# A change to a kernel

A Trainium2 kernel in raw Bass. Each change is traced through the code before it is run; then its result is given, and at the end why.

## The inputs

The reference program's inputs, by name, type and shape:

~~~text
x: float32 [8, 256, 128]
ctx_1024: float32 [8, 256, 128]
g_xattn: float32 [2]
g_ffn: float32 [2]
L0_xattn_Wq: float32 [128, 128]
L0_xattn_Wk: float32 [128, 128]
L0_xattn_Wv: float32 [128, 128]
L0_xattn_lambda_q1: float32 [4]
L0_xattn_lambda_q2: float32 [4]
L0_xattn_lambda_k1: float32 [4]
L0_xattn_lambda_k2: float32 [4]
L0_ffn_gate_w: float32 [128, 8]
L0_ffn_gate_b: float32 [8]
L0_ffn_w1: float32 [8, 128, 512]
L0_ffn_b1: float32 [8, 512]
L0_ffn_w2: float32 [8, 512, 128]
L0_ffn_b2: float32 [8, 128]
L1_xattn_ln_l_w: float32 [128]
L1_xattn_ln_l_b: float32 [128]
L1_xattn_ln_c_w: float32 [128]
L1_xattn_ln_c_b: float32 [128]
L1_xattn_Wq: float32 [128, 1024]
L1_xattn_Wkv: float32 [128, 2048]
L1_xattn_Wo: float32 [1024, 128]
L1_xattn_bo: float32 [128]
L1_ffn_W_lin: float32 [128, 128]
L1_ffn_b_lin: float32 [128]
L1_ffn_gate_w: float32 [8, 128]
L1_ffn_left: float32 [8, 128, 4]
L1_ffn_right: float32 [8, 4, 128]
~~~

## The kernel

This version passes the check below. Parts that the changes do not touch are left out, as marked.

~~~python
from contextlib import ExitStack
from math import exp
import concourse.bass as bass
from concourse import mybir
F32 = mybir.dt.float32
BF16 = mybir.dt.bfloat16
F16 = mybir.dt.float16
F32R = mybir.dt.float32r
ALU = mybir.AluOpType
ACT = mybir.ActivationFunctionType
AX = mybir.AxisListType
P = 128
BATCH, SEQ, DIM = 8, 256, 128
TILES = BATCH * SEQ // P
TPB = SEQ // P
BANK = 512
TPK = BANK // P
CHUNKS = TILES // TPK
EPS = 1e-5
SUBW, HEADS_A, HEADW_A = 4, 16, 8
ROWT, GROUPS = 4, 8
Q_PARTS = (0, 0, 0, 1, 1, 2)
K_PARTS = (0, 1, 2, 0, 1, 0)
PAIRS = len(Q_PARTS)
KROWS = PAIRS * SUBW
MROWS = 2
SLOTS = 3
VPARTS = 3
VCOLS = VPARTS * HEADW_A + 1
LAMBDA_INIT = 0.8
SCALE_A = SUBW ** -0.5
PRING = 8
LAG = 5
A_TILES = ROWT * GROUPS
B_TILES = 2 * GROUPS
QUARTER = 4
HALF = GROUPS // 2
LOADS = 2 * ROWT + 1
COMBINE_LINKS = 7
COMBINE_AT = 8
EXPERTS, CAP, FF = 8, 80, 512
FCH = FF // P
EROWS = EXPERTS * CAP
ECH = EROWS // P
EHALF = EROWS // 2
def lo_on_vector(b, k):
    if isinstance(b, int) and b == BATCH - 1:
        return k % 2 == 1
    return k % 4 == 3
LO_V = sum(lo_on_vector(0, t) for t in range(B_TILES))
LO_G = B_TILES - LO_V
WIDE, HEADS_B, HEADW_B = 1024, 16, 64
PAIRS_B = HEADS_B // 2
SCALE_B = HEADW_B ** -0.5
CLIP = 11.0
RING_B = 4
LAG_B = 2
HEADC_B = HEADW_B + 1
VMID_B, VLOW_B = HEADC_B, HEADC_B + HEADW_B
VCOLS_B = VLOW_B + HEADW_B
AHEAD_B = 2
JOBS_V = 4
V_AT = 2
RING_QK = 4
JOBS_FIRST = [("qk", 0)] + [("v", j) for j in range(JOBS_V)] + [("qk", 1)]
def jobs_with(m, last):
    jobs = [] if last and m + AHEAD_B >= PAIRS_B else [("qk", (m + AHEAD_B) % PAIRS_B, (m + AHEAD_B) // PAIRS_B)]
    if not last and 0 <= m - V_AT < JOBS_V:
        jobs.append(("v", m - V_AT, 1))
    return jobs
JOBS_B = sum(len(jobs_with(m, False)) for m in range(PAIRS_B))
assert JOBS_B % 2 == 0 and len(JOBS_FIRST) % 2 == 0
def job_count(b, m, last=False):
    return b * JOBS_B + (len(JOBS_FIRST) + sum(len(jobs_with(i, last)) for i in range(m)))
def jobs_for_pair(b, m, last=False):
    if m >= AHEAD_B:
        return job_count(b, m - AHEAD_B, last) + 1
    if isinstance(b, int) and b == 0:
        return JOBS_FIRST.index(("qk", m)) + 1
    return job_count(b - 1, PAIRS_B - AHEAD_B + m) + 1
RANK = 4
ER = EXPERTS * RANK
class Chain:
    def __init__(self, eng, sem):
        self.eng, self.sem, self.n, self.base = eng, sem, 0, 0
    def mark(self, ins):
        ins.then_inc(self.sem, 1)
        self.n += 1
    def follow(self):
        self.eng.wait_ge(self.sem, self.base + self.n)
    def link(self, ins):
        self.mark(ins)
        self.follow()
# ... lines 94 to 105 left out
def batch_pairs(eng, step, chain=None, links=0):
    step(0, 0, True, False)
    turns = (BATCH - 2) // 2
    with eng.Fori(0, turns) as i:
        if chain:
            start, chain.base = chain.n, i * (2 * links)
        for j in (1, 2):
            step(i * 2 + j, j % 2, False, False)
    if chain:
        assert chain.n - start == 2 * links
        chain.n, chain.base = start + turns * 2 * links, 0
    step(BATCH - 1, (BATCH - 1) % 2, False, True)
def build(nc, I, out):
    with ExitStack() as ctx:
        def sb(name, shape, dt=F32, scope=ctx):
            return scope.enter_context(nc.sbuf_tensor(name, shape, dt))
        def sem(name):
            return ctx.enter_context(nc.semaphore(name))
        ps = ctx.enter_context(nc.psum_tensor("ps", [P, 8, BANK], F32))
        BANK_A, BANK_B, BANK_O, BANK_M = (0, 1), (2, 4), 6, 7
        ident = sb("ident", [P, P])
# ... lines 127 to 146 left out
        gates = sb("gates", [P, 4])
        tg = sb("tg", [P, 4])
        lam = sb("lam", [P, 1])
        coef = sb("coef", [P, 2])
        wq1 = sb("wq1", [P, WIDE])
        wkv1 = sb("wkv1", [P, 2 * WIDE])
        wo1 = sb("wo1", [P, PAIRS_B, DIM])
        lnf = sb("lnf", [P, 4])
        bo1 = sb("bo1", [P, DIM])
        wl_in, gw_in = sb("wl_in", [P, DIM]), sb("gw_in", [EXPERTS, DIM])
        wlT = sb("wlT", [P, DIM])
        gl = sb("gl", [P, EXPERTS + ER])
        right_b = sb("right_b", [ER + 1, DIM])
        gate_w, gate_b = sb("gate_w", [P, EXPERTS]), sb("gate_b", [P, EXPERTS])
        b1_in, b1T = sb("b1_in", [EXPERTS * FCH, P]), sb("b1T", [P, EXPERTS * FCH])
        b2_in, b2T = sb("b2_in", [EXPERTS, P]), sb("b2T", [P, EXPERTS])
        iota_e = sb("iota_e", [P, TILES, EXPERTS])
        place0 = sb("place0", [P, EXPERTS, TILES])
        keep_sum = sb("keep_sum", [P, EXPERTS, TILES])
        places = sb("places", [P, EROWS], F16)
        place_p = sb("place_p", [P, ECH])
        before = sb("before", [P, P], BF16)
        onesb = sb("onesb", [P, P], BF16)
        onesh = sb("onesh", [P, P], F16)
        attn0, ffn0 = ExitStack(), ExitStack()
# ... lines 172 to 235 left out
        on = [sb(f"on{i}", [P, TPB, 2, HEADW_B], F32, attn1) for i in range(2)]
        oT = [sb(f"oT{i}", [P, PAIRS_B, SEQ], F32, attn1) for i in range(2)]
        ysum = sb("ysum", [P, TPB, DIM], F32, attn1)
        wq_parts = [sb(f"wq_parts{p}", [P, WIDE], F32R, attn1) for p in range(2)]
        wkv_parts = [sb(f"wkv_parts{p}", [P, 2 * WIDE], F32R, attn1) for p in range(2)]
        attn1.close()
        ffn1 = ExitStack()
        xn3 = sb("xn3", [P, TILES, DIM], F32, ffn1)
        xT3 = sb("xT3", [P, TILES, P], F32, ffn1)
        lt = sb("lt", [P, TILES, EXPERTS + ER], F32, ffn1)
        sc = sb("sc", [P, TILES, EXPERTS], F32, ffn1)
        rest = sb("rest", [P, TILES, EXPERTS], F32, ffn1)
        cand = sb("cand", [P, TILES, EXPERTS], F32, ffn1)
        best = sb("best", [P, 2, TILES, EXPERTS], F32, ffn1)
        u16 = sb("u16", [P, TILES], F32, ffn1)
        tw = sb("tw", [P, TILES, ER], F32, ffn1)
        twT = sb("twT", [ER + 1, TILES * P], F32, ffn1)
        base = sb("base", [P, TILES, DIM], F32, ffn1)
        ffn1.close()
        qk_dram = nc.dram_tensor("qk_dram", [2, ROWT, (KROWS + MROWS) * GROUPS, TILES * P], BF16).ap()
        ld_x, ld_c, ld_w, ld_small = sem("ld_x"), sem("ld_c"), sem("ld_w"), sem("ld_small")
        out_stored = sem("out_stored")
        dve_self, act_self, pool_self = sem("dve_self"), sem("act_self"), sem("pool_self")
        consts_ready = sem("consts_ready")
        var_ready, std_ready, xn_ready = sem("var_ready"), sem("std_ready"), sem("xn_ready")
        job_full, job_out = sem("job_full"), sem("job_out")
        qk_split = sem("qk_split")
        qk_first, qk_rest = sem("qk_first"), sem("qk_rest")
        fill_ready, slot_clear = sem("fill_ready"), sem("slot_clear")
# ... lines 265 to 285 left out
        y_full, y_biased, yrow_full, yrow_out, y_split = sem("y_full"), sem("y_biased"), sem("yrow_full"), sem("yrow_out"), sem("y_split")
        moe_full, moe_used = sem("moe_full"), sem("moe_used")
        ld_l1 = sem("ld_l1")
        ones1_ready = sem("ones1_ready")
        ctxT_full, ctxT_out = sem("ctxT_full"), sem("ctxT_out")
        batch_loaded = [sem(f"batch_loaded{i}") for i in range(2)]
        weights_split, tok_high, tok_split = sem("weights_split"), sem("tok_high"), sem("tok_split")
        proj_full, proj_high, proj_used = sem("proj_full"), sem("proj_high"), sem("proj_used")
        v1_mid, v1_split = sem("v1_mid"), sem("v1_split")
        s_full, s_exp, s_clip, s_low = sem("s_full"), sem("s_exp"), sem("s_clip"), sem("s_low")
        o_full, o_norm, oT_full, oT_out = sem("o_full"), sem("o_norm"), sem("oT_full"), sem("oT_out")
        out_full, out_used = sem("out_full"), sem("out_used")
        ld_f1 = sem("ld_f1")
        w1T_full, w1T_out = sem("w1T_full"), sem("w1T_out")
        lt_full, lt_out = sem("lt_full"), sem("lt_out")
        sc_shifted, sc_exp, tw_ready = sem("sc_shifted"), sem("sc_exp"), sem("tw_ready")
        twT_full, twT_out, twT_ones = sem("twT_full"), sem("twT_out"), sem("twT_ones")
        base_full, base_out, base_added = sem("base_full"), sem("base_out"), sem("base_added")
        lin_full, lin_used = sem("lin_full"), sem("lin_used")
        block = ctx.enter_context(nc.Block())
        JOBS = [("w", 0)] + [(what, c) for c in range(CHUNKS) for what in ("cT", "xT", "q", "k", "v")]
        job_at = {job: n for n, job in enumerate(JOBS)}
        def hi_of(k):
            return pexp[k % PRING][:].bitcast(BF16).rearrange("p r n (t two) -> p r n t two", two=2)[:, :, :, :, 1]
        def clip_hi_of(m):
            return pclip[m % RING_B][:].bitcast(BF16).rearrange("p n r (t two) -> p n r t two", two=2)[:, :, :, :, 1]
        def proj_bank(n):
            return ps[:, (5, 7)[n % 2], :]
        def qk_pieces(n, pair):
            bank, slot = proj_bank(n), pair % RING_QK
            rows = [slice(HEADW_B * r, HEADW_B * (r + 1)) for r in range(2)]
            return [([q[rows[r], r, :] for q in q_parts[slot]], bank[rows[r], 0:SEQ]) for r in range(2)] + \
                   [([k[:] for k in k_parts[slot]], bank[:, SEQ:2 * SEQ])]
        def v_piece(par, j, at):
            t, half = divmod(j, 2)
            return v1[par][:, t, 8 * half:8 * half + 8, at:at + HEADW_B]
        def first_tokens(src):
            return src[:, 0:TPB, :].rearrange("p t n -> p (t n)")
        def by_head(bank):
            return bank.rearrange("p (h d) -> p h d", d=HEADW_B)
        def head_bank(k):
            return BANK_B[k % 2]
        @block.sync
        def _(sp):
# ... lines 330 to 341 left out
            sp.dma_start(b1_in[:], I["L0_ffn_b1"].rearrange("e (c f) -> (e c) f", f=P)).then_inc(ld_ffn, 16)
            sp.dma_start(b2_in[:], I["L0_ffn_b2"]).then_inc(ld_ffn, 16)
            sp.dma_start(wq1[:], I["L1_xattn_Wq"]).then_inc(ld_l1, 16)
            sp.dma_start(wkv1[:], I["L1_xattn_Wkv"]).then_inc(ld_l1, 16)
            sp.dma_start(wo1[:], I["L1_xattn_Wo"].rearrange("(m p) d -> p m d", p=P)).then_inc(ld_l1, 16)
            for k, n in enumerate(("ln_l_w", "ln_l_b", "ln_c_w", "ln_c_b")):
                sp.dma_start(lnf[:, k:k + 1], I["L1_xattn_" + n].rearrange("(d o) -> d o", o=1)).then_inc(ld_l1, 16)
            sp.dma_start(bo1[:], I["L1_xattn_bo"].partition_broadcast(P)).then_inc(ld_l1, 16)
            sp.dma_start(wl_in[:], I["L1_ffn_W_lin"]).then_inc(ld_f1, 16)
            sp.dma_start(gw_in[:], I["L1_ffn_gate_w"]).then_inc(ld_f1, 16)
            sp.dma_start(gl[:, EXPERTS:].rearrange("p (e r) -> p e r", r=RANK),
                         I["L1_ffn_left"].rearrange("e d r -> d e r")).then_inc(ld_f1, 16)
            sp.dma_start(right_b[0:ER, :], I["L1_ffn_right"].rearrange("e r o -> (e r) o")).then_inc(ld_f1, 16)
            sp.dma_start(right_b[ER:ER + 1, :], I["L1_ffn_b_lin"].rearrange("(a d) -> a d", a=1)).then_inc(ld_f1, 16)
            sp.wait_ge(fill_ready, 1)
            def store_fill(c, stored):
                for side in range(2):
                    sp.dma_start(qk_dram[side, :, KROWS * GROUPS:, BANK * c:BANK * c + BANK], mfill[:, side, :]).then_inc(stored, 16)
            store_fill(0, qk_first)
            def store_parts(cols, done, stored):
                for side, which in enumerate((Q_PARTS, K_PARTS)):
                    sp.wait_ge(qk_split, 2 * done - 1 + side)
                    for pair, part in enumerate(which):
                        rows = slice(pair * SUBW * GROUPS, (pair + 1) * SUBW * GROUPS)
                        sp.dma_start(qk_dram[side, :, rows, cols], parts[:, side, part, cols]).then_inc(stored, 16)
            store_parts(slice(0, BANK), 1, qk_first)
            sp.wait_ge(qk_first, 16 * 2 * (PAIRS + 1))
            sp.wait_ge(v_split, 1)
            def load_batch(b, s):
                for r in range(ROWT):
                    row = P // ROWT * r
                    for side, dst in enumerate((qaug[s][row:row + KROWS + MROWS, :, :],
                                                kaug[s][row:row + KROWS + MROWS, :, r, :])):
                        sp.dma_start(dst, qk_dram[side, r, :, bass.ds(b * SEQ, SEQ)].rearrange(
                            "(c g) t -> c g t", g=GROUPS)).then_inc(aug_loaded[s], 16)
                sp.dma_start(vbuf[s][:], vp[:, bass.ds(b * TPB, TPB), :, :]).then_inc(aug_loaded[s], 16)
            def m_rows(b, s, half):
                sp.wait_ge(m_copied, b * 2 + half + 1)
                for r in range(ROWT):
                    row = P // ROWT * r + KROWS
                    sp.dma_start(qaug[s][row:row + MROWS, HALF * half:HALF * half + HALF, :],
                                 mT[half][r * MROWS * HALF:(r + 1) * MROWS * HALF, :]).then_inc(m_loaded[s][half], 16)
# ... lines 384 to 408 left out
            def load_tokens(b, par):
                for side, src in enumerate((latT, cT)):
                    sp.dma_start(tok_b[par][:, side, :].rearrange("p (t n) -> p t n", n=P),
                                 src[:, bass.ds(b * TPB, TPB), :]).then_inc(batch_loaded[par], 16)
            sp.wait_ge(ctxT_out, CHUNKS)
            sp.wait_ge(xT_out, 2 * CHUNKS)
            load_tokens(1, 1)
            with sp.Fori(0, (BATCH - 2) // 2) as i:
                for j in range(2):
                    sp.wait_ge(tok_split, i * 2 + (j + 1))
                    load_tokens(i * 2 + (j + 2), j)
            for c in range(CHUNKS):
                sp.wait_ge(lin_used, TPK * (c + 1))
                sp.dma_start(tok(out)[:, TPK * c:TPK * c + TPK, :], x[:, TPK * c:TPK * c + TPK, :]).then_inc(out_stored, 16)
            sp.wait_ge(out_stored, 16 * CHUNKS)
        @block.gpsimd
        def _(pool):
            c = Chain(pool, pool_self)
            nc.gpsimd.memset(table_in[:], 1.0)
            c.link(nc.gpsimd.memset(ident[:], 0.0))
            c.link(nc.gpsimd.affine_select(out=ident[:], in_=ident[:], compare_op=ALU.not_equal, fill=1.0, base=0,
                                           pattern=[[-1, P]], channel_multiplier=1))
            nc.gpsimd.tensor_copy(identb[:], ident[:]).then_inc(consts_ready, 1)
            c.link(nc.gpsimd.memset(mfill[:, 0, :], 0.0))
            nc.gpsimd.memset(mfill[:, 1, :], 1.0).then_inc(fill_ready, 1)
            for s in range(SLOTS):
                nc.gpsimd.memset(qaug[s][:].bitcast(F32), 0.0)
                nc.gpsimd.memset(kaug[s][:].bitcast(F32), 0.0).then_inc(slot_clear, 1)
                if s == 0:
                    c.link(nc.gpsimd.memset(vp[:, :, :, VCOLS - 1:VCOLS], 1.0))
            for n in range(CHUNKS):
                pool.wait_ge(job_out, job_at[("v", n)] + 1)
                tiles = slice(TPK * n, TPK * n + TPK)
                heads = lambda ap: ap[:, tiles, :].rearrange("p t (h w) -> p (t h) w", w=HEADW_A)
                vpart = [vp[:, tiles, :, :].rearrange("p t h c -> p (t h) c")[:, :, HEADW_A * i:HEADW_A * (i + 1)] for i in range(VPARTS)]
                c.link(nc.gpsimd.tensor_copy(vpart[0], heads(v32)))
                c.link(nc.gpsimd.tensor_tensor(heads(vres), heads(v32), vpart[0], ALU.subtract))
# ... lines 446 to 457 left out
            def step(b, s, turn, first, last):
                for k in range(B_TILES):
                    if not lo_on_vector(b, k):
                        pool.wait_ge(exp_done, b * B_TILES + k + 1)
                        nc.gpsimd.tensor_tensor(plo[k % PRING][:], pexp[k % PRING][:], hi_of(k), ALU.subtract).then_inc(lo_pool, 1)
            batches(pool, step)
            pool.wait_ge(x1_ready, 1)
            pool.wait_ge(xn_ready, CHUNKS * 2)
            c.link(nc.gpsimd.tensor_copy(xn1_high[:], xn1[:]))
            nc.gpsimd.tensor_tensor(xn1_low[:], xn1[:], xn1_high[:], ALU.subtract).then_inc(xn1_split, 1)
            pool.wait_ge(ld_l1, 16 * 8)
            for whole, part in ((wq1, wq_parts), (wkv1, wkv_parts)):
                c.link(nc.gpsimd.tensor_copy(part[0][:], whole[:]))
                last = nc.gpsimd.tensor_tensor(part[1][:], whole[:], part[0][:], ALU.subtract)
            last.then_inc(weights_split, 1)
            pool.wait_ge(moe_used, TILES)
            for parts_of in q_parts:
                for part in parts_of:
# ... lines 476 to 479 left out
            def split_v(b, par, j):
                pool.wait_ge(v1_mid, b * JOBS_V + (j + 1))
                nc.gpsimd.tensor_tensor(v_piece(par, j, VLOW_B), by_head(v1res[j % 2][:]), v_piece(par, j, VMID_B),
                                        ALU.subtract).then_inc(v1_split, 1)
            for j in range(JOBS_V):
                split_v(0, 0, j)
            def step(b, par, first, last):
                for m in range(PAIRS_B):
                    pool.wait_ge(s_clip, b * PAIRS_B + (m + 1))
                    nc.gpsimd.tensor_tensor(pclo[m % RING_B][:], pclip[m % RING_B][:], clip_hi_of(m), ALU.subtract).then_inc(s_low, 1)
                    for what, j, ahead in jobs_with(m, last):
                        if what == "v":
                            split_v(b + ahead, 1 - par, j)
            batch_pairs(pool, step)
            pool.wait_ge(out_used, BATCH)
            nc.gpsimd.memset(twT[ER:ER + 1, :], 1.0).then_inc(twT_ones, 1)
            pool.wait_ge(xn_ready, CHUNKS * 4)
            pool.wait_ge(twT_ones, 1)
            for n in range(CHUNKS):
                pool.wait_ge(base_out, n + 1)
                tiles = slice(TPK * n, TPK * n + TPK)
                nc.gpsimd.tensor_tensor(x[:, tiles, :], x[:, tiles, :], base[:, tiles, :], ALU.add).then_inc(base_added, 1)
        @block.tensor
        def _(pe):
            pe.wait_ge(consts_ready, 1)
            for n, (what, c) in enumerate(JOBS):
                bank = ps[:, n % 8, :]
                if n >= 8:
                    pe.wait_ge(job_out, n - 7)
                if what == "w":
                    pe.wait_ge(ld_w, 48)
                    for k in range(3):
                        mm = nc.tensor.transpose(bank[:, P * k:P * k + P], w3[:, k, :], ident[:])
                elif what in ("xT", "cT"):
                    if what == "xT":
# ... lines 515 to 531 left out
            def score_a(b, s, a):
                g, r = a // ROWT, a % ROWT
                if not (isinstance(b, int) and b * A_TILES + a < 2):
                    pe.wait_ge(a_used, b * A_TILES + (a - 1))
                for t in range(TPB):
                    mm = nc.tensor.matmul(ps[:, BANK_A[a % 2], SEQ * t:SEQ * t + SEQ],
                                          qaug[s][:, g, P * t:P * t + P], kaug[s][:, g, r, :],
                                          start=True, stop=True)
                mm.then_inc(a_full, 1)
            def turn_max(b, half):
                pe.wait_ge(m_split, b * 2 + half + 1)
                if not (isinstance(b, int) and b * 2 + half < 1):
                    pe.wait_ge(m_copied, b * 2 + half)
                for t in range(TPB):
                    mm = nc.tensor.transpose(
                        ps[0:ROWT * MROWS * HALF, BANK_M, 0:SEQ // 2].bitcast(BF16)[:, P * t:P * t + P],
                        mpart[half][:, t, :, :, :], identb[:])
                mm.then_inc(m_turned, 1)
# ... lines 550 to 587 left out
            def turn_x(src, n):
                for i in range(CHUNKS):
                    pe.wait_ge(xn_ready, CHUNKS * n + i + 1)
                    for t in range(TPK):
                        mm = nc.tensor.transpose(ps[:, i, P * t:P * t + P], src[:, TPK * i + t, :], ident[:])
                    mm.then_inc(xT_full, 1)
# ... lines 594 to 622 left out
            nc.tensor.transpose(ps[:, 4, EXPERTS * FCH:EXPERTS * FCH + EXPERTS], b2_in[:],
                                ident[0:EXPERTS, 0:EXPERTS]).then_inc(bT_full, 1)
            turn_x(xn1, 1)
            pe.wait_ge(xT_out, CHUNKS)
# ... lines 627 to 631 left out
            nc.tensor.matmul(ps[:, 6, 0:EXPERTS * TILES], before[:], mask[:], start=True, stop=False)
            nc.tensor.matmul(ps[:, 6, 0:EXPERTS * TILES], onesb[:], prior[:], start=False, stop=True).then_inc(rank_full, 1)
            pe.wait_ge(diag_ready, 1)
            for n in range(CHUNKS):
                nc.tensor.matmul(ps[:, n, :], onesh[:], diag[:, TPK * n:TPK * n + TPK, :], start=True, stop=True).then_inc(row_full, 1)
            pe.wait_ge(xn1_split, 1)
            for t in range(TILES):
# ... lines 639 to 706 left out
            def scores(b, m, last):
                pe.wait_ge(proj_used, jobs_for_pair(b, m, last))
                if not (isinstance(b, int) and b * PAIRS_B + m < 2):
                    pe.wait_ge(s_exp, b * PAIRS_B + (m - 1))
                slot = m % RING_QK
                for t in range(TPB):
                    for i, (a, c) in enumerate(((0, 0), (0, 1), (1, 0))):
                        mm = nc.tensor.matmul(ps[:, 2 * (m % 2) + t, :], k_parts[slot][a][:, P * t:P * t + P],
                                              q_parts[slot][c][:], start=i == 0, stop=i == 2)
                mm.then_inc(s_full, 1)
            def apply_v(b, par, m):
                if m == 0:
                    pe.wait_ge(v1_split, (b + 1) * JOBS_V)
                pe.wait_ge(s_low, b * PAIRS_B + (m + 1))
                if not (isinstance(b, int) and b * PAIRS_B + m < 1):
                    pe.wait_ge(o_norm, b * PAIRS_B + m)
                for t in range(TPB):
                    for r in range(2):
                        at, v = (2 * t + r) * HEADC_B, v1[par][:, :, 2 * m + r, :]
                        whole, width = ps[:, 4, at:at + HEADC_B], ps[:, 4, at:at + HEADW_B]
                        for nt in range(TPB):
                            high, low = clip_hi_of(m)[:, nt, r, P * t:P * t + P], pclo[m % RING_B][:, nt, r, P * t:P * t + P]
                            nc.tensor.matmul(whole, high, v[:, nt, 0:HEADC_B], start=nt == 0, stop=False)
                            nc.tensor.matmul(width, high, v[:, nt, VMID_B:VLOW_B], start=False, stop=False)
                            nc.tensor.matmul(width, high, v[:, nt, VLOW_B:VCOLS_B], start=False, stop=False)
                            nc.tensor.matmul(width, low, v[:, nt, VMID_B:VLOW_B], start=False, stop=False)
                            mm = nc.tensor.matmul(whole, low, v[:, nt, 0:HEADC_B], start=False, stop=nt == TPB - 1)
                mm.then_inc(o_full, 1)
            def turn_o(b, par, m):
                pe.wait_ge(o_norm, b * PAIRS_B + (m + 1))
                if not (isinstance(b, int) and b * PAIRS_B + m < 1):
                    pe.wait_ge(oT_out, b * PAIRS_B + m)
                if m == 0 and not (isinstance(b, int) and b == 0):
                    pe.wait_ge(out_used, b)
                for t in range(TPB):
                    mm = nc.tensor.transpose(ps[:, 6, P * t:P * t + P],
                                             on[m % 2][:, t, :, :].rearrange("p r d -> p (r d)"), ident[:])
                mm.then_inc(oT_full, 1)
            def output(b, par):
                pe.wait_ge(oT_out, (b + 1) * PAIRS_B)
                for t in range(TPB):
                    for m in range(PAIRS_B):
                        mm = nc.tensor.matmul(ps[:, 6, P * t:P * t + P], oT[par][:, m, P * t:P * t + P], wo1[:, m, :],
                                              start=m == 0, stop=m == PAIRS_B - 1)
                mm.then_inc(out_full, 1)
# ... lines 752 to 755 left out
            def earlier(do, b, par, m, lag, first):
                if m >= lag:
                    do(b, par, m - lag)
                elif not first:
                    do(b - 1, 1 - par, PAIRS_B - lag + m)
# ... lines 761 to 771 left out
                                output(b - 1, 1 - par)
                            earlier(apply_v, b, par, m, LAG_B, first)
                    if not jobs_with(m, last):
                        earlier(apply_v, b, par, m, LAG_B, first)
                    earlier(turn_o, b, par, m, LAG_B + 1, first)
            batch_pairs(pe, step)
            last_b, par = BATCH - 1, (BATCH - 1) % 2
            for m in range(LAG_B + 1):
                if m < LAG_B:
                    apply_v(last_b, par, PAIRS_B - LAG_B + m)
                turn_o(last_b, par, PAIRS_B - LAG_B - 1 + m)
            output(last_b, par)
            pe.wait_ge(ld_f1, 16 * 5)
            pe.wait_ge(out_used, BATCH)
            nc.tensor.transpose(ps[:, 4, 0:P], wl_in[:], ident[:])
            nc.tensor.transpose(ps[:, 4, P:P + EXPERTS], gw_in[:], ident[0:EXPERTS, 0:EXPERTS]).then_inc(w1T_full, 1)
            turn_x(xn3, 3)
            pe.wait_ge(w1T_out, 1)
            pe.wait_ge(xT_out, 3 * CHUNKS)
            for t in range(TILES):
                mm = nc.tensor.matmul(ps[:, 5 + t // 8, (EXPERTS + ER) * (t % 8):(EXPERTS + ER) * (t % 8 + 1)], xT3[:, t, :], gl[:],
                                      start=True, stop=True)
            mm.then_inc(lt_full, 1)
            for n in range(CHUNKS):
                for t in range(TPK):
                    mm = nc.tensor.matmul(ps[:, n, P * t:P * t + P], xT3[:, TPK * n + t, :], wlT[:], start=True, stop=True)
                mm.then_inc(base_full, 1)
            pe.wait_ge(tw_ready, 1)
            pe.wait_ge(base_out, CHUNKS)
            for n in range(CHUNKS):
                for t in range(TPK):
                    mm = nc.tensor.transpose(ps[0:ER, n, P * t:P * t + P], tw[:, TPK * n + t, :], ident[:])
                mm.then_inc(twT_full, 1)
            pe.wait_ge(twT_ones, 1)
            for t in range(TILES):
                pe.wait_ge(twT_out, t // TPK + 1)
                if t >= 4:
                    pe.wait_ge(lin_used, t - 3)
                bank = ps[:, 4 + t % 4, 0:DIM]
                nc.tensor.matmul(bank, twT[:, P * t:P * t + P], right_b[:], start=True, stop=True).then_inc(lin_full, 1)
        @block.scalar
        def _(act):
            c = Chain(act, act_self)
            def job(what, n):
                act.wait_ge(job_full, job_at[(what, n)] + 1)
                return ps[:, job_at[(what, n)] % 8, :]
            def root(n, twice=False):
                act.wait_ge(var_ready, n + 1)
                if twice:
                    root_of = nc.scalar.activation(std[:], mv[:, :, 1], ACT.Sqrt, bias=eps[:, 1:2], scale=1 + EPS)
                else:
                    root_of = nc.scalar.activation(std[:], mv[:, :, 1], ACT.Sqrt, bias=eps[:, 0:1])
                root_of.then_inc(std_ready, 1)
            def load_table(func):
                nc.scalar.activation(table_in[:], table_in[:], func)
            root(0)
            src = job("w", 0)
            for k in range(2):
                nc.scalar.activation(w3T[:, k, :].rearrange("p (r d g) -> p r g d", r=ROWT, g=GROUPS),
                                     src[:, P * k:P * k + P].rearrange("p (r g d) -> p r g d", r=ROWT, g=GROUPS), ACT.Copy)
            nc.scalar.activation(w3T[:, 2, :], src[:, 2 * P:3 * P], ACT.Copy).then_inc(job_out, 1)
            for what, n in JOBS[1:]:
                tiles, cols = slice(TPK * n, TPK * n + TPK), slice(BANK * n, BANK * n + BANK)
                dst = {"xT": xT[:, tiles, :], "cT": cT[:, tiles, :], "v": v32[:, tiles, :],
                       "q": qk32[:, 0, cols], "k": qk32[:, 1, cols]}[what]
                nc.scalar.activation(dst, job(what, n), ACT.Copy).then_inc(job_out, 1)
            act.wait_ge(lam_sum, 1)
            nc.scalar.activation(tg[:], gates[:], ACT.Tanh)
            nc.scalar.activation(lam_e[:], lam_s[:], ACT.Exp).then_inc(lam_exp, 1)
            def copy_max(b, half):
                act.wait_ge(m_turned, b * 2 + half + 1)
                nc.scalar.activation(mT[half][:], ps[0:ROWT * MROWS * HALF, BANK_M, 0:SEQ // 2].bitcast(BF16), ACT.Copy).then_inc(m_copied, 1)
            def save_o(b, s, q):
                act.wait_ge(pv_done, b * B_TILES + (q + 1) * QUARTER)
                nc.scalar.activation(oraw[s][:, :, q, :],
                                     ps[:, BANK_O, 0:TPB * ROWT * 2 * VCOLS].rearrange("p (a c) -> p a c", c=2 * VCOLS),
                                     ACT.Copy).then_inc(o_saved, 1)
            def step(b, s, turn, first, last):
                for k in range(B_TILES):
# ... lines 851 to 854 left out
                    nc.scalar.activation(pexp[k % PRING][:], ps[:, bank:bank + 2, :].rearrange("p r (n t) -> p r n t", n=TPB),
                                         ACT.Exp, scale=SCALE_A).then_inc(exp_done, 1)
                    if k == 1 and not first:
                        copy_max(b, 1)
# ... lines 859 to 876 left out
            nc.scalar.activation(b1T[:], ps[:, 4, 0:EXPERTS * FCH], ACT.Copy)
            nc.scalar.activation(b2T[:], ps[:, 4, EXPERTS * FCH:EXPERTS * FCH + EXPERTS], ACT.Copy).then_inc(bT_out, 1)
            root(1)
            for n in range(CHUNKS):
                act.wait_ge(xT_full, n + 1)
                nc.scalar.activation(xT1[:, TPK * n:TPK * n + TPK, :], ps[:, n, :], ACT.Copy).then_inc(xT_out, 1)
            act.wait_ge(ctx_var, 1)
            nc.scalar.activation(std_c[:], mv_c[:, :, 1], ACT.Sqrt, bias=eps[:, 0:1]).then_inc(ctx_std, 1)
            load_table(ACT.Exp)
            act.wait_ge(logits_max, 1)
            nc.scalar.activation(lg[:], lg[:], ACT.Exp).then_inc(logits_exp, 1)
            for n in range(CHUNKS):
                act.wait_ge(row_full, n + 1)
                nc.scalar.activation(place_row[:, BANK * n:BANK * n + BANK], ps[:, n, :], ACT.Copy).then_inc(row_out, 1)
            act.wait_ge(onehot_used, TILES)
            for half in range(2):
# ... lines 893 to 899 left out
            nc.scalar.activation(yrow[:, 0:4, :], ps[:, 4, :], ACT.Copy)
            nc.scalar.activation(yrow[:, 4:ECH, :], ps[:, 5, 0:P], ACT.Copy).then_inc(yrow_out, 1)
            act.wait_ge(ld_l1, 16 * 8)
            for n in range(CHUNKS):
# ... lines 904 to 913 left out
            def split_tokens(b, par):
                if isinstance(b, int) and b == 0:
                    act.wait_ge(xT_out, CHUNKS + 1)
                    act.wait_ge(ctxT_out, 1)
                    for side, src in enumerate((latT, cT)):
                        last = nc.scalar.activation(tok_parts[par][0][:, side, :], first_tokens(src), ACT.Copy)
                    last.then_inc(tok_high, 1)
                    return
                act.wait_ge(batch_loaded[par], (b - par) * 16 + par * 32)
                nc.scalar.activation(tok_parts[par][0][:], tok_b[par][:], ACT.Copy).then_inc(tok_high, 1)
            def copy_proj(count, n, what, j, par):
                act.wait_ge(proj_full, count + 1)
                if what == "qk":
                    for dst, src in qk_pieces(n, j):
                        last = nc.scalar.activation(dst[0], src, ACT.Copy)
                else:
                    last = nc.scalar.activation(v_piece(par, j, 0), by_head(proj_bank(n)), ACT.Copy)
                last.then_inc(proj_high, 1)
            def copy_oT(b, par, m):
                act.wait_ge(oT_full, b * PAIRS_B + (m + 1))
                nc.scalar.activation(oT[par][:, m, :], ps[:, 6, 0:SEQ], ACT.Copy).then_inc(oT_out, 1)
            act.wait_ge(ones1_ready, 1)
            split_tokens(0, 0)
            for n, (what, j) in enumerate(JOBS_FIRST):
                copy_proj(n, n, what, j, 0)
            def step(b, par, first, last):
                n = 0
                for m in range(PAIRS_B):
# ... lines 942 to 944 left out
                    nc.scalar.activation(pclip[m % RING_B][:], ps[:, 2 * (m % 2):2 * (m % 2) + 2, :].rearrange("p n (r t) -> p n r t", r=2),
                                         ACT.Exp, scale=SCALE_B).then_inc(s_exp, 1)
                    if m == 1 and not last:
                        split_tokens(b + 1, 1 - par)
# ... lines 949 to 954 left out
                        copy_oT(b - 1, 1 - par, PAIRS_B - LAG_B - 1 + m)
            batch_pairs(act, step)
            for m in range(PAIRS_B - LAG_B - 1, PAIRS_B):
                copy_oT(BATCH - 1, (BATCH - 1) % 2, m)
            load_table(ACT.Sqrt)
            act.wait_ge(w1T_full, 1)
            nc.scalar.activation(wlT[:], ps[:, 4, 0:P], ACT.Copy)
            nc.scalar.activation(gl[:, 0:EXPERTS], ps[:, 4, P:P + EXPERTS], ACT.Copy).then_inc(w1T_out, 1)
            root(3)
            for n in range(CHUNKS):
                act.wait_ge(xT_full, 2 * CHUNKS + n + 1)
                nc.scalar.activation(xT3[:, TPK * n:TPK * n + TPK, :], ps[:, n, :], ACT.Copy).then_inc(xT_out, 1)
            for n in range(CHUNKS):
                act.wait_ge(base_full, n + 1)
                nc.scalar.activation(base[:, TPK * n:TPK * n + TPK, :], ps[:, n, :], ACT.Copy, scale=tg[:, 3:4]).then_inc(base_out, 1)
            act.wait_ge(sc_shifted, 1)
            nc.scalar.activation(sc[:], sc[:], ACT.Exp).then_inc(sc_exp, 1)
            for n in range(CHUNKS):
                act.wait_ge(twT_full, n + 1)
                nc.scalar.activation(twT[0:ER, BANK * n:BANK * n + BANK], ps[0:ER, n, :], ACT.Copy).then_inc(twT_out, 1)
        @block.vector
        def _(dve):
            c = Chain(dve, dve_self)
            nc.vector.memset(eps[:, 0:1], EPS)
            nc.vector.memset(eps[:, 1:2], EPS * EPS)
            def stats(src, tiles=range(TILES)):
                for t in tiles:
                    last = nc.vector.bn_stats(stat[:, t, :], src[:, t, :])
                return last
            def variances(last):
                c.link(last)
                for t in range(TILES):
                    last = nc.vector.bn_aggr(mv[:, t, :], stat[:, t, :])
                last.then_inc(var_ready, 1)
            def norm(n, src, dst):
                dve.wait_ge(std_ready, n + 1)
                c.link(nc.vector.reciprocal(rstd[:], std[:]))
                for t in range(TILES):
                    last = nc.vector.tensor_scalar(dst[:, t, :], src[:, t, :], mv[:, t, 0:1], rstd[:, t:t + 1], ALU.subtract, ALU.mult)
                    if t % TPK == TPK - 1:
                        last.then_inc(xn_ready, 1)
# ... lines 996 to 999 left out
            c.link(nc.vector.tensor_tensor(lam_pr[:], lam_in[:, 0:4:2, :], lam_in[:, 1:4:2, :], ALU.mult))
            nc.vector.tensor_reduce(lam_s[:], lam_pr[:], AX.X, ALU.add).then_inc(lam_sum, 1)
            for n in range(CHUNKS):
                cols = slice(BANK * n, BANK * n + BANK)
# ... lines 1004 to 1015 left out
            def max_a(b, a):
                g, r = a // ROWT, a % ROWT
                dve.wait_ge(a_full, b * A_TILES + (a + 1))
                nc.vector.tensor_reduce(nmax[g // HALF][:, :, r, g % HALF],
                                        ps[:, BANK_A[a % 2], :].rearrange("p (t n) -> p t n", t=TPB),
                                        AX.X, ALU.max, negate=True).then_inc(a_used, 1)
            def split_max(b, half):
                dve.wait_ge(a_used, b * A_TILES + (half + 1) * (A_TILES // 2))
                whole = nmax[half][:].rearrange("p t r g -> p (t r) g")
                part = mpart[half][:].rearrange("p t r m g -> p (t r) m g")
                c.link(nc.vector.tensor_copy(part[:, :, 0, :], whole))
                nc.vector.tensor_tensor(part[:, :, 1, :], whole, part[:, :, 0, :], ALU.subtract).then_inc(m_split, 1)
# ... lines 1028 to 1116 left out
            nc.vector.tensor_tensor(diag[:], ident[:].unsqueeze(1).broadcast_to([P, TILES, P]),
                                    place[:].unsqueeze(2).broadcast_to([P, TILES, P]), ALU.mult).then_inc(diag_ready, 1)
            for t in range(TILES):
                if t >= 4:
# ... lines 1121 to 1128 left out
            for e in range(EXPERTS):
                dve.wait_ge(h_full, e + 1)
                nc.vector.tensor_tensor(hidden[:, FCH * e:FCH * e + FCH, :], ps[:, e % 4, 0:FCH * CAP].rearrange("p (f c) -> p f c", f=FCH),
                                        b1T[:, FCH * e:FCH * e + FCH].unsqueeze(2).broadcast_to([P, FCH, CAP]), ALU.add).then_inc(h_biased, 1)
            dve.wait_ge(ctx_std, 1)
            c.link(nc.vector.reciprocal(rstd_c[:], std_c[:]))
# ... lines 1135 to 1138 left out
            for half in range(2):
                dve.wait_ge(y_full, half + 1)
                nc.vector.tensor_tensor(yT[:, EHALF * half:EHALF * half + EHALF].rearrange("p (e c) -> p e c", c=CAP),
                                        ps[:, 6 + half, 0:EHALF].rearrange("p (e c) -> p e c", c=CAP),
                                        b2T[:, 4 * half:4 * half + 4].unsqueeze(2).broadcast_to([P, 4, CAP]), ALU.add).then_inc(y_biased, 1)
            dve.wait_ge(yrow_out, 1)
            c.link(nc.vector.tensor_copy(ypart[:, 0], yrow[:]))
# ... lines 1146 to 1148 left out
            for t in range(TILES + 1):
                if t < TILES:
                    dve.wait_ge(moe_full, t + 1)
                    nc.vector.scalar_tensor_tensor(x[:, t, :], ps[:, t % 4, 0:DIM], gprob[:, t:t + 1], x[:, t, :], ALU.mult, ALU.add).then_inc(moe_used, 1)
                if t > 0:
                    dve.wait_ge(moe_used, t)
# ... lines 1155 to 1158 left out
            def split_tokens(b, par):
                dve.wait_ge(tok_high, b + 1)
                if isinstance(b, int) and b == 0:
                    for side, src in enumerate((latT, cT)):
                        last = nc.vector.tensor_tensor(tok_parts[par][1][:, side, :], first_tokens(src), tok_parts[par][0][:, side, :], ALU.subtract)
                    last.then_inc(tok_split, 1)
                    return
                nc.vector.tensor_tensor(tok_parts[par][1][:], tok_b[par][:], tok_parts[par][0][:], ALU.subtract).then_inc(tok_split, 1)
# ... lines 1167 to 1179 left out
            def norm_o(b, m):
                dve.wait_ge(o_full, b * PAIRS_B + (m + 1))
                src = ps[:, 4, 0:2 * TPB * HEADC_B].rearrange("p (a c) -> p a c", c=HEADC_B)
                c.link(nc.vector.reciprocal(rsum[m % 2][:], src[:, :, HEADW_B]))
                nc.vector.tensor_tensor(on[m % 2][:].rearrange("p t r d -> p (t r) d"), src[:, :, 0:HEADW_B],
                                        rsum[m % 2][:].unsqueeze(2).broadcast_to([P, 2 * TPB, HEADW_B]),
                                        ALU.mult).then_inc(o_norm, 1)
            def add_output(b):
                dve.wait_ge(out_full, b + 1)
                c.link(nc.vector.tensor_tensor(ysum[:], ps[:, 6, 0:SEQ].rearrange("p (t d) -> p t d", t=TPB),
                                               bo1[:].unsqueeze(1).broadcast_to([P, TPB, DIM]), ALU.add))
                xb = x[:, bass.ds(b * TPB, TPB), :]
                nc.vector.scalar_tensor_tensor(xb, ysum[:], tg[:, 1:2], xb, ALU.mult, ALU.add).then_inc(out_used, 1)
            dve.wait_ge(ones1_ready, 1)
            split_tokens(0, 0)
            for n, (what, j) in enumerate(JOBS_FIRST):
                copy_proj(n, n, what, j, 0, 0)
            def tail(b, par, m, first):
                if m == LAG_B + 1 and not first:
                    add_output(b - 1)
                if m >= LAG_B:
                    norm_o(b, m - LAG_B)
                elif not first:
                    norm_o(b - 1, PAIRS_B - LAG_B + m)
            def step(b, par, first, last):
                for m in range(PAIRS_B):
# ... lines 1206 to 1215 left out
                    if last and m > LAG_B + 1:
                        dve.wait_ge(out_used, BATCH - 1)
                        stats(x, range(TILES - TPB)[m - LAG_B - 2::PAIRS_B - LAG_B - 2])
            batch_pairs(dve, step, c, PAIRS_B + 1)
            norm_o(BATCH - 1, PAIRS_B - 2)
            norm_o(BATCH - 1, PAIRS_B - 1)
            add_output(BATCH - 1)
            dve.wait_ge(out_used, BATCH)
            variances(stats(x, range(TILES - TPB, TILES)))
            norm(3, x, xn3)
# ... lines 1226 to 1231 left out
            c.link(nc.vector.tensor_reduce(u16[:], logits, AX.X, ALU.max))
            nc.vector.tensor_tensor(sc[:], logits, over_e(u16[:]), ALU.subtract).then_inc(sc_shifted, 1)
            dve.wait_ge(sc_exp, 1)
            c.link(nc.vector.tensor_reduce(u16[:], sc[:], AX.X, ALU.add))
            c.link(nc.vector.reciprocal(u16[:], u16[:]))
            c.link(nc.vector.tensor_tensor(sc[:], sc[:], over_e(u16[:]), ALU.mult))
            left = sc
            for n in range(2):
                c.link(nc.vector.tensor_reduce(u16[:], left[:], AX.X, ALU.max))
                c.link(nc.vector.tensor_tensor(cand[:], left[:], over_e(u16[:]), ALU.is_lt))
                c.link(nc.vector.scalar_tensor_tensor(cand[:], cand[:], float(EXPERTS), iota_e[:], ALU.mult, ALU.add))
                c.link(nc.vector.tensor_reduce(u16[:], cand[:], AX.X, ALU.min))
                c.link(nc.vector.tensor_tensor(best[:, n], iota_e[:], over_e(u16[:]), ALU.is_equal))
                if n == 0:
                    c.link(nc.vector.scalar_tensor_tensor(rest[:], best[:, 0], -2.0, sc[:], ALU.mult, ALU.add))
                    left = rest
            c.link(nc.vector.tensor_tensor(cand[:], best[:, 0], best[:, 1], ALU.add))
            c.link(nc.vector.tensor_tensor(cand[:], cand[:], sc[:], ALU.mult))
            nc.vector.tensor_tensor(tw[:].rearrange("p t (e r) -> p t e r", r=RANK),
                                    lt[:, :, EXPERTS:].rearrange("p t (e r) -> p t e r", r=RANK),
                                    cand[:].unsqueeze(3).broadcast_to([P, TILES, EXPERTS, RANK]), ALU.mult).then_inc(tw_ready, 1)
            for t in range(TILES):
                if t % TPK == 0:
                    dve.wait_ge(base_added, t // TPK + 1)
                dve.wait_ge(lin_full, t + 1)
                nc.vector.scalar_tensor_tensor(x[:, t, :], ps[:, 4 + t % 4, 0:DIM], tg[:, 3:4], x[:, t, :], ALU.mult, ALU.add).then_inc(lin_used, 1)
INPUTS = ['x', 'ctx_1024', 'g_xattn', 'g_ffn', 'L0_xattn_Wq', 'L0_xattn_Wk', 'L0_xattn_Wv', 'L0_xattn_lambda_q1',
          'L0_xattn_lambda_q2', 'L0_xattn_lambda_k1', 'L0_xattn_lambda_k2', 'L0_ffn_gate_w', 'L0_ffn_gate_b',
          'L0_ffn_w1', 'L0_ffn_b1', 'L0_ffn_w2', 'L0_ffn_b2', 'L1_xattn_ln_l_w', 'L1_xattn_ln_l_b',
          'L1_xattn_ln_c_w', 'L1_xattn_ln_c_b', 'L1_xattn_Wq', 'L1_xattn_Wkv', 'L1_xattn_Wo', 'L1_xattn_bo',
          'L1_ffn_W_lin', 'L1_ffn_b_lin', 'L1_ffn_gate_w', 'L1_ffn_left', 'L1_ffn_right']
def kernel(**inputs):
    import numpy as np
    import concourse.bacc as bacc
    from concourse.bass_utils import run_bass_kernel_spmd
    nc = bacc.Bacc("TRN2", target_bir_lowering=False, num_devices=1)
    arrays, args = {}, {}
    for name in INPUTS:
        a = np.ascontiguousarray(inputs[name])
        arrays["in_" + name] = a
        args[name] = nc.dram_tensor("in_" + name, a.shape, mybir.dt.from_np(a.dtype), kind="ExternalInput").ap()
    out = nc.dram_tensor("out", (BATCH, SEQ, DIM), F32, kind="ExternalOutput").ap()
# ... lines 1274 to 1277 left out
~~~

## The check

Each version is built for the chip and then run in the instruction-level simulator with its race detector on. The run must end, and the outputs must be finite and agree with the reference within bounds. A version can fail by a data race, a semaphore race, a deadlock, NaN or inf, wrong values, a read of memory that it has not written, or a refusal by the build. The simulator fills memory that was never written with NaN and refuses most reads of bytes that still belong to an earlier tile.

## Change 1, to the kernel above

~~~diff
--- before.py
+++ after.py
@@ -156,7 +156,8 @@
         wl_in, gw_in = sb("wl_in", [P, DIM]), sb("gw_in", [EXPERTS, DIM])
         wlT = sb("wlT", [P, DIM])
         gl = sb("gl", [P, EXPERTS + ER])
-        right_b = sb("right_b", [ER + 1, DIM])
+        right = sb("right", [P, DIM])
+        blin_row, ones_row = sb("blin_row", [1, DIM]), sb("ones_row", [1, P])
         gate_w, gate_b = sb("gate_w", [P, EXPERTS]), sb("gate_b", [P, EXPERTS])
         b1_in, b1T = sb("b1_in", [EXPERTS * FCH, P]), sb("b1T", [P, EXPERTS * FCH])
         b2_in, b2T = sb("b2_in", [EXPERTS, P]), sb("b2T", [P, EXPERTS])
@@ -249,7 +250,7 @@
         best = sb("best", [P, 2, TILES, EXPERTS], F32, ffn1)
         u16 = sb("u16", [P, TILES], F32, ffn1)
         tw = sb("tw", [P, TILES, ER], F32, ffn1)
-        twT = sb("twT", [ER + 1, TILES * P], F32, ffn1)
+        twT = sb("twT", [P, CHUNKS * P], F32, ffn1)
         base = sb("base", [P, TILES, DIM], F32, ffn1)
         ffn1.close()
         qk_dram = nc.dram_tensor("qk_dram", [2, ROWT, (KROWS + MROWS) * GROUPS, TILES * P], BF16).ap()
@@ -299,7 +300,7 @@
         w1T_full, w1T_out = sem("w1T_full"), sem("w1T_out")
         lt_full, lt_out = sem("lt_full"), sem("lt_out")
         sc_shifted, sc_exp, tw_ready = sem("sc_shifted"), sem("sc_exp"), sem("tw_ready")
-        twT_full, twT_out, twT_ones = sem("twT_full"), sem("twT_out"), sem("twT_ones")
+        twT_full, twT_out = sem("twT_full"), sem("twT_out")
         base_full, base_out, base_added = sem("base_full"), sem("base_out"), sem("base_added")
         lin_full, lin_used = sem("lin_full"), sem("lin_used")
         block = ctx.enter_context(nc.Block())
@@ -351,8 +352,9 @@
             sp.dma_start(gw_in[:], I["L1_ffn_gate_w"]).then_inc(ld_f1, 16)
             sp.dma_start(gl[:, EXPERTS:].rearrange("p (e r) -> p e r", r=RANK),
                          I["L1_ffn_left"].rearrange("e d r -> d e r")).then_inc(ld_f1, 16)
-            sp.dma_start(right_b[0:ER, :], I["L1_ffn_right"].rearrange("e r o -> (e r) o")).then_inc(ld_f1, 16)
-            sp.dma_start(right_b[ER:ER + 1, :], I["L1_ffn_b_lin"].rearrange("(a d) -> a d", a=1)).then_inc(ld_f1, 16)
+            for t in range(TPK):
+                sp.dma_start(right[ER * t:ER * (t + 1), :], I["L1_ffn_right"].rearrange("e r o -> (e r) o")).then_inc(ld_f1, 16)
+            sp.dma_start(blin_row[:], I["L1_ffn_b_lin"].rearrange("(a d) -> a d", a=1)).then_inc(ld_f1, 16)
             sp.wait_ge(fill_ready, 1)
             def store_fill(c, stored):
                 for side in range(2):
@@ -418,13 +420,14 @@
                     sp.wait_ge(tok_split, i * 2 + (j + 1))
                     load_tokens(i * 2 + (j + 2), j)
             for c in range(CHUNKS):
-                sp.wait_ge(lin_used, TPK * (c + 1))
+                sp.wait_ge(lin_used, c + 1)
                 sp.dma_start(tok(out)[:, TPK * c:TPK * c + TPK, :], x[:, TPK * c:TPK * c + TPK, :]).then_inc(out_stored, 16)
             sp.wait_ge(out_stored, 16 * CHUNKS)
         @block.gpsimd
         def _(pool):
             c = Chain(pool, pool_self)
             nc.gpsimd.memset(table_in[:], 1.0)
+            nc.gpsimd.memset(ones_row[:], 1.0)
             c.link(nc.gpsimd.memset(ident[:], 0.0))
             c.link(nc.gpsimd.affine_select(out=ident[:], in_=ident[:], compare_op=ALU.not_equal, fill=1.0, base=0,
                                            pattern=[[-1, P]], channel_multiplier=1))
@@ -491,10 +494,7 @@
                         if what == "v":
                             split_v(b + ahead, 1 - par, j)
             batch_pairs(pool, step)
-            pool.wait_ge(out_used, BATCH)
-            nc.gpsimd.memset(twT[ER:ER + 1, :], 1.0).then_inc(twT_ones, 1)
             pool.wait_ge(xn_ready, CHUNKS * 4)
-            pool.wait_ge(twT_ones, 1)
             for n in range(CHUNKS):
                 pool.wait_ge(base_out, n + 1)
                 tiles = slice(TPK * n, TPK * n + TPK)
@@ -781,7 +781,7 @@
                     apply_v(last_b, par, PAIRS_B - LAG_B + m)
                 turn_o(last_b, par, PAIRS_B - LAG_B - 1 + m)
             output(last_b, par)
-            pe.wait_ge(ld_f1, 16 * 5)
+            pe.wait_ge(ld_f1, 16 * (4 + TPK))
             pe.wait_ge(out_used, BATCH)
             nc.tensor.transpose(ps[:, 4, 0:P], wl_in[:], ident[:])
             nc.tensor.transpose(ps[:, 4, P:P + EXPERTS], gw_in[:], ident[0:EXPERTS, 0:EXPERTS]).then_inc(w1T_full, 1)
@@ -794,21 +794,21 @@
             mm.then_inc(lt_full, 1)
             for n in range(CHUNKS):
                 for t in range(TPK):
-                    mm = nc.tensor.matmul(ps[:, n, P * t:P * t + P], xT3[:, TPK * n + t, :], wlT[:], start=True, stop=True)
+                    bank = ps[:, n, P * t:P * t + P]
+                    nc.tensor.matmul(bank, xT3[:, TPK * n + t, :], wlT[:], start=True, stop=False)
+                    mm = nc.tensor.matmul(bank, ones_row[:], blin_row[:], start=False, stop=True)
                 mm.then_inc(base_full, 1)
             pe.wait_ge(tw_ready, 1)
+            for n in range(CHUNKS):
+                mm = nc.tensor.transpose(ps[:, 4, P * n:P * n + P], tw[:, TPK * n:TPK * n + TPK, :].rearrange("p t n -> p (t n)"), ident[:])
+            mm.then_inc(twT_full, 1)
             pe.wait_ge(base_out, CHUNKS)
+            pe.wait_ge(twT_out, 1)
             for n in range(CHUNKS):
                 for t in range(TPK):
-                    mm = nc.tensor.transpose(ps[0:ER, n, P * t:P * t + P], tw[:, TPK * n + t, :], ident[:])
-                mm.then_inc(twT_full, 1)
-            pe.wait_ge(twT_ones, 1)
-            for t in range(TILES):
-                pe.wait_ge(twT_out, t // TPK + 1)
-                if t >= 4:
-                    pe.wait_ge(lin_used, t - 3)
-                bank = ps[:, 4 + t % 4, 0:DIM]
-                nc.tensor.matmul(bank, twT[:, P * t:P * t + P], right_b[:], start=True, stop=True).then_inc(lin_full, 1)
+                    rows = slice(ER * t, ER * (t + 1))
+                    mm = nc.tensor.matmul(ps[:, n, P * t:P * t + P], twT[rows, P * n:P * n + P], right[rows, :], start=True, stop=True)
+                mm.then_inc(lin_full, 1)
         @block.scalar
         def _(act):
             c = Chain(act, act_self)
@@ -964,14 +964,14 @@
             for n in range(CHUNKS):
                 act.wait_ge(xT_full, 2 * CHUNKS + n + 1)
                 nc.scalar.activation(xT3[:, TPK * n:TPK * n + TPK, :], ps[:, n, :], ACT.Copy).then_inc(xT_out, 1)
+            load_table(ACT.Exp)
+            act.wait_ge(sc_shifted, 1)
+            nc.scalar.activation(sc[:], sc[:], ACT.Exp).then_inc(sc_exp, 1)
             for n in range(CHUNKS):
                 act.wait_ge(base_full, n + 1)
                 nc.scalar.activation(base[:, TPK * n:TPK * n + TPK, :], ps[:, n, :], ACT.Copy, scale=tg[:, 3:4]).then_inc(base_out, 1)
-            act.wait_ge(sc_shifted, 1)
-            nc.scalar.activation(sc[:], sc[:], ACT.Exp).then_inc(sc_exp, 1)
-            for n in range(CHUNKS):
-                act.wait_ge(twT_full, n + 1)
-                nc.scalar.activation(twT[0:ER, BANK * n:BANK * n + BANK], ps[0:ER, n, :], ACT.Copy).then_inc(twT_out, 1)
+            act.wait_ge(twT_full, 1)
+            nc.scalar.activation(twT[:], ps[:, 4, :], ACT.Copy).then_inc(twT_out, 1)
         @block.vector
         def _(dve):
             c = Chain(dve, dve_self)
@@ -1250,11 +1250,12 @@
             nc.vector.tensor_tensor(tw[:].rearrange("p t (e r) -> p t e r", r=RANK),
                                     lt[:, :, EXPERTS:].rearrange("p t (e r) -> p t e r", r=RANK),
                                     cand[:].unsqueeze(3).broadcast_to([P, TILES, EXPERTS, RANK]), ALU.mult).then_inc(tw_ready, 1)
-            for t in range(TILES):
-                if t % TPK == 0:
-                    dve.wait_ge(base_added, t // TPK + 1)
-                dve.wait_ge(lin_full, t + 1)
-                nc.vector.scalar_tensor_tensor(x[:, t, :], ps[:, 4 + t % 4, 0:DIM], tg[:, 3:4], x[:, t, :], ALU.mult, ALU.add).then_inc(lin_used, 1)
+            for n in range(CHUNKS):
+                tiles = slice(TPK * n, TPK * n + TPK)
+                dve.wait_ge(base_added, n + 1)
+                dve.wait_ge(lin_full, n + 1)
+                nc.vector.scalar_tensor_tensor(x[:, tiles, :], ps[:, n, :].rearrange("p (t d) -> p t d", t=TPK), tg[:, 3:4], x[:, tiles, :],
+                                               ALU.mult, ALU.add).then_inc(lin_used, 1)
 INPUTS = ['x', 'ctx_1024', 'g_xattn', 'g_ffn', 'L0_xattn_Wq', 'L0_xattn_Wk', 'L0_xattn_Wv', 'L0_xattn_lambda_q1',
           'L0_xattn_lambda_q2', 'L0_xattn_lambda_k1', 'L0_xattn_lambda_k2', 'L0_ffn_gate_w', 'L0_ffn_gate_b',
           'L0_ffn_w1', 'L0_ffn_b1', 'L0_ffn_w2', 'L0_ffn_b2', 'L1_xattn_ln_l_w', 'L1_xattn_ln_l_b',
~~~

### Trace

1. Hunks in order (ER = 32, TPK = 4, CHUNKS = 4, TILES = 16).
- `right_b` [33,128] becomes `right` [128,128], plus `blin_row` [1,128] and `ones_row` [1,128].
- `twT` goes from [33,2048] to [128,512].
- Semaphore `twT_ones` is dropped.
- SP: four DMAs of the right factor into `right[32t:32t+32]` and one into `blin_row`, all on `ld_f1`.
- SP: stores wait for `lin_used >= c + 1`.
- Pool: `memset(ones_row)` at the start.
- Pool: the `out_used` wait, the `twT` memset and the `twT_ones` wait are removed.
- PE: the `ld_f1` wait becomes `16 * (4 + TPK)`.
- PE: base gains a K=1 bias matmul in banks 0-3; four transposes go into bank 4; final matmuls take rows 32t into bank n; waits on `twT_out`, `base_out`.
- ACT: `load_table(ACT.Exp)` added, the exp of `sc` moved before the base copies, one copy of bank 4 into `twT`.
- DVE: the final add runs per chunk from bank n.

2. Does `ld_f1` match its count? The DMAs are `wl_in`, `gw_in`, `gl`, four of `right`, and `blin_row`: 8 × 16 = 128. The wait is 16 × 8 = 128, the full total, so no partial set of increments meets it.

3. Is `ones_row` written before PE reads it? The memset precedes `c.link(memset(ident))`, and Pool follows that link, then `tensor_copy(identb...)` raises `consts_ready`, which PE waits on first. Partition 0 belongs to Q7 core 0 in every one of these instructions, and the Trainium skill, TensorE: Matmul & The Clock Gate, gives GpSimd as FIFO per Q7 core. The memset carries no increment of its own, so a strict detector might object, but the ordering holds through `consts_ready`. `blin_row` is covered by step 2. Space: `right` keeps 512 B per partition, the two rows add 1 KiB in the outer scope, `twT` shrinks from 8 KiB to 2 KiB; the total cannot be formed from the printed lines.

4. Is the base with bias right? For n=0, t=0: `start=True` into bank 0 columns 0-127, then `ones_row` (K=1, M=128) times `blin_row` (N=128) with `start=False` adds b_lin on all 128 partitions. For t=1 the `start=True` clears the bank's written bits but not the data of columns 0-127, whose group is already closed. The same holds up to n=3, t=3. ACT scales by `tg[:, 3:4]`; the old code scaled the bias by the same `tg[:, 3:4]` in the DVE add. The sum is unchanged. The second matmul reads operands at partition 0 only, and the first spans all rows, so both start at row position 0 and accumulate on the same columns.

5. Does the moved exp deadlock? ACT waits `sc_shifted >= 1` before the base copies. DVE raises it after reading `logits`; lines 1226 to 1231, where the `lt_full` wait would stand, are left out. PE raises `lt_full` after `w1T_out` and `xT_out >= 12`, both of which ACT raises earlier in its stream. PE then issues base matmuls with no wait, waits `tw_ready`, which needs `sc_exp`, which needs only `sc_shifted`. PE then waits `base_out >= 4` and `twT_out >= 1`, which ACT gives after `base_full` 1-4 and `twT_full`. No printed cycle exists.

6. The new `load_table(ACT.Exp)` reads and writes `table_in` in place. Its previous accessor is `load_table(ACT.Sqrt)` on ACT. Between them: `w1T_out` is incremented by a later ACT instruction, PE waits on it, but ACT itself waits `xT_full`, raised by transposes issued before PE's `w1T_out` wait. `root(3)` raises `std_ready`, DVE waits on it in `norm(3)` and raises `xn_ready`, PE waits and raises `xT_full`, and ACT waits on `xT_full` 9-12. That chain puts the Sqrt load before the new load. Values: all small and finite.

7. Bank 4 transposes. Input `tw[:, 4n:4n+4, :]` is [128, 128] contiguous, output columns 128n to 128n+127, partition index 32t + r. The last reader of bank 4 is ACT's copy raising `w1T_out`, and PE passed `pe.wait_ge(w1T_out, 1)`. ACT copies all 512 columns after `twT_full >= 1`, raised by the fourth transpose; matmuls complete in order. `twT` lies in the `ffn1` scope over older tensors, but ACT's write follows `twT_full`, which PE raises after `out_used >= BATCH`. All [128,512] is written.

8. Removed Pool waits. `out_used >= 8` goes, yet `xn_ready >= 16` comes from `norm(3)`, which DVE issues after its own `dve.wait_ge(out_used, BATCH)`. The add on `x` stays behind it. Removed `lin_used` wait on PE: banks 0-3 are each written once in the final loop, after `base_out >= 4` has freed them.

9. DVE and SP counts. `lin_full` and `lin_used` now reach 1, 2, 3, 4. For n=0 DVE waits `base_added >= 1` and `lin_full >= 1`, reads bank 0, while PE goes on in bank 1. For n=3 the waits are 4 and 4, and SP's last wait on `lin_used` is `lin_used >= 4`. These agree.

10. The final matmuls. For n=0: t=0 reads `twT[0:32, 0:128]` and `right[0:32]` and writes `ps[:, 0, 0:128]`; t=1 reads partitions 32-63 and writes `ps[:, 0, 128:256]`; t=2 uses 64-95; t=3 uses 96-127 and writes columns 384-511. The index mapping matches step 7, so the arithmetic is right. Are these writes kept apart? K = 32 with operands starting at 0, 32, 64, 96 places each matmul in its own row group; the Trainium skill, TensorE: Matmul & The Clock Gate, states that the row position follows the operands' start partition, lists 0/32/64/96 as legal, and says such matmuls run concurrently, about 4 ns apart. All four have M = 128, so each writes all four quadrants of bank n. The Trainium skill, PSUM — Partial Sum Buffer, states that different row tiles may not access one bank at the same time, that software must synchronize them, and that such writes raised the collision error at four or more fp32 columns per matmul. Here each writes 128 columns. The inner loop holds no wait between t=0 and t=1; only `mm.then_inc(lin_full, 1)` follows t=3. Disjoint columns do not help, since the rule is per bank and quadrant. The old code used K=33 from partition 0 with a different bank per tile. This conflict arises at n=0, t=1 and repeats in every chunk.

11. Weighing. Counts, shapes, layout and values close in steps 2 to 9. The memset of step 3 is a possible but weak objection. A build refusal of the partition-96 operand is not supported by the cited legal positions. The fault present on every schedule is step 10: four row-tile matmuls write bank 0 with nothing between them. The forecast is a PSUM bank conflict reported as a data race at the second final matmul.

Verdict before the run: it fails with a data race (chance of passing: 17 in 100).

### Result

The version failed with a data race.

~~~text
PsumBankConflict: PSUM bank conflict (core 0): PE WRITE(ps) and the earlier PE WRITE(ps) both use PSUM bank 0, partitions 0-31, and nothing orders them: the earlier instruction is PE instruction #7359 and engine PE is only synchronized with PE instructions through #7358. PSUM collision: two Tensor Engine matmuls from different row tiles (stationary operands at SBUF partitions 0 and 32, tiling mode 32x128) write the same PSUM bank quadrant (partitions 0-127 and 0-127) without ordering. The PE array runs different row tiles of one tiling mode concurrently; on trn2 this is NRT error 1004 (PSUM_COLLISION) at 4 or more fp32 columns per matmul and silently wrong sums at 1-2 columns.
Prior Instruction I-6704 :  PE Matmult wait:S[twT_out]>=1 out=[dt.float32@ps_set:[[4096, 128], [1, 128]]] in=[dt.float32@right_set:[[128, 32], [1, 128]], dt.float32@twT_set:[[512, 32], [1, 128]]] start_tensor_calc=True stop_tensor_calc=True tile_size=(32, 128) tile_position=(0, 0) 
Current Instruction I-6705 :  PE Matmult out=[dt.float32@ps_set+128:[[4096, 128], [1, 128]]] in=[dt.float32@right_set+4096:[[128, 32], [1, 128]], dt.float32@twT_set+16384:[[512, 32], [1, 128]]] start_tensor_calc=True stop_tensor_calc=True tile_size=(32, 128) tile_position=(32, 0) 
~~~

## Trying a fix

Step 10 found it. I-6704 and I-6705 are `n=0`, `t=0` and `t=1`: stationary `twT` at partitions 0 and 32, outputs `ps_set` and `ps_set+128`, both bank 0. Each bank needs one row tile; permuting `tw` gives chunk `n` rows `32n` and bank `n`.

~~~diff
--- before.py
+++ after.py
@@ -807,6 +807,6 @@
             for n in range(CHUNKS):
                 for t in range(TPK):
-                    rows = slice(ER * t, ER * (t + 1))
-                    mm = nc.tensor.matmul(ps[:, n, P * t:P * t + P], twT[rows, P * n:P * n + P], right[rows, :], start=True, stop=True)
+                    rows = slice(ER * n, ER * (n + 1))
+                    mm = nc.tensor.matmul(ps[:, n, P * t:P * t + P], twT[rows, P * t:P * t + P], right[rows, :], start=True, stop=True)
                 mm.then_inc(lin_full, 1)
         @block.scalar
@@ -1248,7 +1248,10 @@
             c.link(nc.vector.tensor_tensor(cand[:], best[:, 0], best[:, 1], ALU.add))
             c.link(nc.vector.tensor_tensor(cand[:], cand[:], sc[:], ALU.mult))
-            nc.vector.tensor_tensor(tw[:].rearrange("p t (e r) -> p t e r", r=RANK),
-                                    lt[:, :, EXPERTS:].rearrange("p t (e r) -> p t e r", r=RANK),
-                                    cand[:].unsqueeze(3).broadcast_to([P, TILES, EXPERTS, RANK]), ALU.mult).then_inc(tw_ready, 1)
+            for n in range(TPK):
+                tiles = slice(n, TILES, TPK)
+                last = nc.vector.tensor_tensor(tw[:, TPK * n:TPK * n + TPK, :].rearrange("p t (e r) -> p t e r", r=RANK),
+                                               lt[:, tiles, EXPERTS:].rearrange("p t (e r) -> p t e r", r=RANK),
+                                               cand[:, tiles, :].unsqueeze(3).broadcast_to([P, TPK, EXPERTS, RANK]), ALU.mult)
+            last.then_inc(tw_ready, 1)
             for n in range(CHUNKS):
                 tiles = slice(TPK * n, TPK * n + TPK)
~~~

Slot `4n + c` of `tw` holds tile `4c + n`, so after the transposes rows `32c` and columns `128n` hold that tile. Bank `c` is then written only from row tile `c`, and `base_out` orders the earlier bias matmuls. DVE and SP counts stay, and no space is added. The risks are the stepped slices of `lt` and `cand`, three writes covered by the last one's `tw_ready`, and a later hidden fault; all look small. Chance of passing: 88 in 100.

The patched version passed the check.

The run confirms that giving each bank of the final loop a single row tile removes the reported conflict, and that the permuted `tw` keeps the values right; the patched version was not run on a chip. The patch cures the fault. It gives up the row-group overlap inside a chunk and splits one DVE product into four. "Each bank needs one row tile" is too strong: a wait between the tiles would also order them.

## Why change 1 failed

The rule comes from the message and from the PSUM page cited in step 10, which agree: row tiles of one tiling mode run concurrently and must not write one bank quadrant unordered, even at disjoint columns. The original final matmuls all started at partition 0, so they shared one row position and queue order was enough.

A chip would be harmed: 128 columns exceeds the threshold of 4 for error 1004 (not run on a chip).

The trace in hindsight. Step 10 decided it and named the reported pair, n=0, t=0 and t=1.

Step 8, "each written once in the final loop": each bank took four matmuls. Step 10, "a different bank per tile": the old code cycled 16 tiles over banks 4-7, reused behind `lin_used >= t - 3`.

The build accepted the operands at partition 96. The unsignalled `ones_row` memset (step 3) and the K=1 bias matmul (step 4) stand in the patched version, so the simulator accepts them; that settles nothing about the chip. Step 5 rested on the left-out `lt_full` wait, and step 8 on left-out `xn_ready` increments.

To carry over. When a change slices matmul operands at partitions 0, 32, 64 and 96, check which PSUM bank and quadrant each row tile writes.
